# A change to a kernel

A Trainium2 kernel in raw Bass. Each change is traced through the code before it is run; then its result is given, and at the end why.

## The inputs

From the reference program:

~~~python
kernel_name = 'mk_flamingo_gated_d1_seqx_r4_2eb7bf'
~~~

The reference program's inputs, by name, type and shape:

~~~text
x: float32 [16, 256, 512]
ctx_2048: float32 [16, 256, 512]
g_xattn: float32 [1]
g_ffn: float32 [1]
L0_xattn_Wq: float32 [512, 2048]
L0_xattn_Wk: float32 [512, 2048]
L0_xattn_Wv: float32 [512, 2048]
L0_xattn_Wo: float32 [2048, 512]
L0_ffn_w_gate: float32 [2048, 512]
L0_ffn_w_up: float32 [2048, 512]
L0_ffn_w_down: float32 [512, 2048]
L0_ffn_ln_weight: float32 [2048]
~~~

## The kernel

This version passes the check below. Parts that the changes do not touch are left out, as marked.

~~~python
from contextlib import ExitStack
import numpy as np
import concourse.bass as bass
from concourse import mybir
F32 = mybir.dt.float32
F16 = mybir.dt.float16
BF16 = mybir.dt.bfloat16
I32 = mybir.dt.int32
U32 = mybir.dt.uint32
ALU = mybir.AluOpType
ACT = mybir.ActivationFunctionType
AX = mybir.AxisListType
ALL_MAX = bass.bass_isa.ReduceOp.max
ALL_ADD = bass.bass_isa.ReduceOp.add
P = 128
HI, LO = 0, 1
PAIRS = ((HI, HI), (HI, LO), (LO, HI))
LN_EPS, QUANT_EPS, RMS_EPS = 1e-5, 1e-5, 1e-6
QP = 127.0
MAGIC = 1.5 * 2.0 ** 23
EXP_BITS = 0x7F800000
# ... lines 22 to 29 stand in the diff
    HD = P
    NH = HD_ALL // HD
    NT = S // P
    KT = D // P
    Q = 4
    NQ = NH // Q
# ... lines 36 to 38 left out
    with ExitStack() as ctx:
        def sb(name, shape, dt):
            return ctx.enter_context(nc.sbuf_tensor(name, shape, dt))
        def sem(name):
            return ctx.enter_context(nc.semaphore(name))
        w_sb = {n: sb(f"w_{n}", [P, 2, KT * HD_ALL], F16) for n in "kqvo"}
        w_view = {n: w_sb[n][:, :, :].rearrange("p a (t n) -> p a t n", t=KT) for n in "kqv"}
        wo_view = w_sb["o"][:, :, :].rearrange("p a (h n) -> p a h n", h=NH)
        w_f32 = {n: w_sb[n][:, :, :].rearrange("p a n -> p (a n)").bitcast(F32) for n in "kqvo"}
# ... lines 48 to 54 stand in the diff
        resid = sb("resid", [P, NT, D], F32)
        split = sb("split", [P, NT, 2, D], F16)
        QK = sb("QK", [P, 2, 2, 2 * S], F16)
        Pf = sb("Pf", [P, 2, NT, S], F32)
# ... lines 59 to 64 stand in the diff
        wscl = sb("wscl", [P, 4], F32)
        gsb = sb("gsb", [P, 2], F32)
        kqk = sb("kqk", [P, 2], F32)
        cmax = sb("cmax", [P, 4], F32)
        bscl = sb("bscl", [P, 8], F32)
# ... lines 70 to 76 stand in the diff
        ssc = sb("ssc", [P, 2, NT], F32)
        rinv = sb("rinv", [P, 2, NT], F32)
# ... lines 79 to 86 stand in the diff
        gate_in, gate_tanh, konst_a, konst_done = sem("gate_in"), sem("gate_tanh"), sem("konst_a"), sem("konst_done")
        ident_zero, ident_done, power_done = sem("ident_zero"), sem("ident_done"), sem("power_done")
        x_in, c_in, resid_in, x1_out = sem("x_in"), sem("c_in"), sem("resid_in"), sem("x1_out")
        bn_done, mv_done, veps_done, rstd_done, rs_done = (sem(n) for n in ("bn_done", "mv_done", "veps_done", "rstd_done", "rs_done"))
        xn_done, split_hi, split_lo = sem("xn_done"), sem("split_hi"), sem("split_lo")
        cmax_done, call_done, cclip_done, cexp_done, cscl_done = (sem(n) for n in ("cmax_done", "call_done", "cclip_done", "cexp_done", "cscl_done"))
        nscl_done, bscl_done, oscl_done = sem("nscl_done"), sem("bscl_done"), sem("oscl_done")
        turned, turned_out = sem("turned"), sem("turned_out")
        qk_done, qk_hi, qk_lo = sem("qk_done"), sem("qk_hi"), sem("qk_lo")
        v_done, v_hi, v_lo = sem("v_done"), sem("v_hi"), sem("v_lo")
        s_done, mx_done, nb_done, exp_done = sem("s_done"), sem("mx_done"), sem("nb_done"), sem("exp_done")
        ssc_done, rinv_done, p_hi, p_lo = sem("ssc_done"), sem("rinv_done"), sem("p_hi"), sem("p_lo")
        pt_done, pt_out, pv_done, o_hi, o_lo = (sem(n) for n in ("pt_done", "pt_out", "pv_done", "o_hi", "o_lo"))
        y_done, y_out = sem("y_done"), sem("y_out")
        dve_passed, pool_passed = sem("dve_passed"), sem("pool_passed")
        block = ctx.enter_context(nc.Block())
        x_tiles = x.rearrange("b (t p) d -> b p t d", p=P)
        c_tiles = ctxt.rearrange("b (t p) d -> b p t d", p=P)
# ... lines 105 to 113 stand in the diff
        def wait(e, s, v):
            if not isinstance(v, int) or v > 0:
                e.wait_ge(s, v)
        def run(e, head_step, finish):
            def quad(b, k, first_quad=False, last=False):
                for i in range(Q):
                    n = b * NH + k * Q + i
                    head_step(n, b, k, i, first_quad, (not last or first_is_zero(k)))
            def first_is_zero(k):
                return isinstance(k, int) and k == 0
# ... lines 124 to 133 stand in the diff
            finish()
        NALL = NB * NH
        def back(k, i, by):
            if isinstance(k, int) and k == 0:
                return (i - by) % NH
# ... lines 139 to 148 stand in the diff
                sp.dma_start(resid[:, :, :], x_tiles[b]).then_inc(resid_in, 16)
# ... lines 150 to 190 stand in the diff
            def ctxt_max(b):
# ... lines 192 to 209 stand in the diff
                for t in range(NT):
                    wait(act, xn_done, NT * b + t + 1)
                    wait(act, turned, 2 * NT * b - NT + t + 1)
                    nc.scalar.activation(split[:, t, HI, :], xraw[:, t, :], ACT.Copy).then_inc(split_hi, 1)
            def split_c(b):
                for t in range(NT):
                    wait(act, cscl_done, b + 1)
                    wait(act, turned, 2 * NT * b + t + 1)
                    nc.scalar.activation(split[:, t, HI, :], craw[:, t, :], ACT.Copy, scale=cmax[:, 3:4]).then_inc(split_hi, 1)
            def v_unit(u, group):
# ... lines 220 to 246 stand in the diff
                for t in range(NT):
                    last = nc.scalar.activation(Pf[:, i % 2, t, :], Sp[i % 2][:, t * S:(t + 1) * S], ACT.Exp,
                                                bias=nb_[:, i % 2, t:t + 1], scale=bscl[:, 0:1],
                                                accum_out=ssum[:, i % 2, t:t + 1])
                last.then_inc(exp_done, 1)
            def pt_copy(n):
                wait(act, pt_done, n + 1)
                wait(act, pv_done, n)
                nc.scalar.activation(PT[:, :, :, :].rearrange("p a t q -> p (a t q)"), PTp16[:, :], ACT.Copy).then_inc(pt_out, 1)
            def qk_high(n, i):
                wait(act, qk_done, n + 1)
                wait(act, s_done, n - 1)
                nc.scalar.activation(QK[:, i % 2, HI, :], QKp[i % 2][:, :], ACT.Copy, scale=PROJ_SCALE).then_inc(qk_hi, 1)
            def o_high(n, h):
                wait(act, pv_done, n + 1)
                nc.scalar.activation(OT[:, bass.ds(h, 1), HI, :].rearrange("p a q -> p (a q)"), Op[:, 0:S], ACT.Copy,
                                     scale=1.0 / PROB_SCALE).then_inc(o_hi, 1)
            def head_step(n, b, k, i, first_quad, with_v):
                live = lambda lag: not first_quad or i >= lag
                quad0 = isinstance(k, int)
                last_batch = isinstance(b, int) and b == NB - 1
                if i > 0:
                    qk_high(n - 1, i - 1)
# ... lines 270 to 289 stand in the diff
                    o_high(n - 4, NH - 4 + lag)
                    if lag < 2:
                        softmax(n - 2, n % 2)
                    if lag < 3:
# ... lines 294 to 296 left out
        def _(dve):
            def x_stats(b):
                wait(dve, x_in, 16 * (b + 1))
                for t in range(NT):
                    nc.vector.bn_stats(bn[:, t, :], xraw[:, t, :]).then_inc(bn_done, 1)
                for t in range(NT):
                    wait_apart(dve, bn_done, NT * b + t + 1, dve_passed)
                    nc.vector.bn_aggr(mv[:, t, :], bn[:, t, :]).then_inc(mv_done, 1)
                for t in range(NT):
                    wait(dve, mv_done, NT * b + t + 1)
                    nc.vector.tensor_scalar_add(mv[:, t, 1:2], mv[:, t, 1:2], LN_EPS).then_inc(veps_done, 1)
            def norm_x(b):
                for t in range(NT):
                    wait(dve, rstd_done, NT * b + t + 1)
                    nc.vector.tensor_scalar_mul(rstd[:, t, 1:2], rstd[:, t, 0:1], LN_SCALE).then_inc(rs_done, 1)
                for t in range(NT):
# ... lines 313 to 322 stand in the diff
                nc.vector.tensor_scalar(scl.bitcast(I32), exp2.bitcast(I32), -1.0, float((254 + TOP) << 23),
                                        ALU.mult, ALU.add).then_inc(s_done_, 1)
            def ctxt_max(b):
                wait(dve, c_in, 16 * (b + 1))
                nc.vector.tensor_reduce(cmax[:, 0:1], craw[:, :, :], AX.XY, ALU.max, apply_absolute_value=True).then_inc(cmax_done, 1)
            def ctxt_scale(b):
                power_of_two(cmax[:, 1:2], bscl[:, 6:7], cmax[:, 2:3], cmax[:, 3:4],
                             (call_done, cclip_done, cexp_done, cscl_done), b + 1)
            def next_scales(b):
                wait(dve, konst_done, 2)
                wait(dve, cexp_done, b + 1)
                wait(dve, bscl_done, 2 * b)
                nc.vector.tensor_scalar(bscl[:, 3:4], cmax[:, 2:3], kqk[:, 0:1], None, ALU.mult).then_inc(nscl_done, 1)
                nc.vector.tensor_scalar(bscl[:, 5:6], cmax[:, 2:3], kqk[:, 1:2], None, ALU.mult).then_inc(nscl_done, 1)
# ... lines 337 to 340 left out
            def split_c_low(b):
                for t in range(NT):
                    wait(dve, split_hi, 2 * NT * b + NT + t + 1)
                    nc.vector.scalar_tensor_tensor(split[:, t, LO, :], craw[:, t, :], cmax[:, 3:4], split[:, t, HI, :],
                                                   ALU.mult, ALU.subtract).then_inc(split_lo, 1)
            def turn_out(b, which):
                for t in range(NT):
                    wait(dve, turned, 2 * NT * b + which * NT + t + 1)
                    par = b % 2
                    dst = xcT[:, bass.ds(par, 1), which, :, :, t * P:(t + 1) * P].rearrange("p o a k q -> p (o a k) q")
                    nc.vector.tensor_copy(dst, MISC[t][:, :].bitcast(F16).rearrange("p (a q) -> p a q", q=P)).then_inc(turned_out, 1)
            def v_low(u, group):
# ... lines 353 to 389 stand in the diff
            norm_x(0)
            ctxt_scale(0)
# ... lines 392 to 408 stand in the diff
                wait(dve, mx_done, n + 1)
                nc.vector.tensor_scalar(nb_[:, i % 2, :], mx[:, i % 2, :], bscl[:, 1:2], None, ALU.mult).then_inc(nb_done, 1)
            def probabilities(n, i):
                wait(dve, exp_done, n + 1)
# ... lines 413 to 421 left out
                for t in range(NT):
                    last = nc.vector.scalar_tensor_tensor(Ps[:, i % 2, LO, t, :], Pf[:, i % 2, t, :], rinv[:, i % 2, t:t + 1],
                                                          Ps[:, i % 2, HI, t, :], ALU.mult, ALU.subtract)
                last.then_inc(p_lo, 1)
            def qk_low(n, i):
                wait(dve, qk_hi, n + 1)
                nc.vector.scalar_tensor_tensor(QK[:, i % 2, LO, :], QKp[i % 2][:, :], PROJ_SCALE, QK[:, i % 2, HI, :],
                                               ALU.mult, ALU.subtract).then_inc(qk_lo, 1)
            def o_low(n, h):
                wait(dve, o_hi, n + 1)
                at = lambda part: OT[:, bass.ds(h, 1), part, :].rearrange("p a q -> p (a q)")
                nc.vector.scalar_tensor_tensor(at(LO), Op[:, 0:S], 1.0 / PROB_SCALE, at(HI), ALU.mult, ALU.subtract).then_inc(o_lo, 1)
            def output(b):
                wait(dve, resid_in, 16 * (b + 1))
                for t in range(NT):
                    wait(dve, y_done, NT * b + t + 1)
                    nc.vector.scalar_tensor_tensor(resid[:, t, :], MISC[t][:, :], bscl[:, 2:3], resid[:, t, :],
                                                   ALU.mult, ALU.add).then_inc(y_out, 1)
# ... lines 440 to 445 stand in the diff
                if live(4):
                    o_low(n - 4, back(k, i, 4))
                if live(2):
                    probabilities(n - 2, i)
                if live(1):
                    if quad0 and i == 1:
# ... lines 452 to 482 stand in the diff
                    o_low(n - 4, NH - 4 + lag)
                    if lag < 2:
                        probabilities(n - 2, n % 2)
                    if lag < 1:
                        row_max(n - 1, (n - 1) % 2)
                output(NB - 1)
# ... lines 489 to 508 stand in the diff
                for kt in range(KT):
                    for pw, pm in PAIRS:
                        last = nc.tensor.matmul(
                            QKp[i % 2][:, side * S:(side + 1) * S],
                            w[:, pw, kt, bass.ds(h * P, P)],
                            xcT[:, bass.ds(par, 1), side, pm, kt, :].rearrange("p a q -> p (a q)"),
                            start=(kt == 0 and (pw, pm) == PAIRS[0]), stop=(kt == KT - 1 and (pw, pm) == PAIRS[-1]))
                return last
            def v_tiles(u, b, group, tenant):
# ... lines 518 to 536 left out
            def turn_probs(n, i):
                wait(pe, p_lo, n + 1)
                wait(pe, pt_out, n)
                for part in (HI, LO):
                    for kt in range(NT):
                        for t in range(NT):
                            at = (part * NT + kt) * S + t * P
                            last = nc.tensor.transpose(PTp16[:, at:at + P], Ps[:, i % 2, part, t, kt * P:(kt + 1) * P], ident[:, :])
                last.then_inc(pt_done, 1)
            def values(n, h):
                wait(pe, pt_out, n + 1)
                wait(pe, o_lo, n)
                for kt in range(NT):
                    for pv, pp in PAIRS:
                        last = nc.tensor.matmul(Op[:, 0:S], V[:, pv, kt, bass.ds(h * P, P)], PT[:, pp, kt, :],
# ... lines 552 to 558 stand in the diff
                    for h in range(NH):
                        for po, pw in PAIRS:
                            last = nc.tensor.matmul(MISC[t][:, :], OT[:, h, po, t * P:(t + 1) * P], wo_view[:, pw, h, :],
# ... lines 562 to 571 stand in the diff
                quad0 = isinstance(k, int)
                last_batch = isinstance(b, int) and b == NB - 1
# ... lines 574 to 601 stand in the diff
                    turn_probs(n - 3, (n - 3) % 2)
                    if lag < 1:
                        scores(n - 1, (n - 1) % 2)
                    values(n - 3, NH - 3 + lag)
                output(NB - 1, (v_lo, NT * (NB * NQ - 1)))
            run(pe, head_step, finish)
def feed_forward(nc, x1, gate, w_gate, w_up, w_down, ln_weight, out):
    T, D = x1.shape
# ... lines 610 to 612 left out
    CH = 512
    NC = I // CH
    GROUP = 8
    XS = 6
    assert (KD, NC, KI) == (4, 4, 16) and TILES % 2 == 0
    with ExitStack() as ctx:
        def sb(name, shape, dt):
            return ctx.enter_context(nc.sbuf_tensor(name, shape, dt))
        def sem(name):
            return ctx.enter_context(nc.semaphore(name))
# ... lines 623 to 636 left out
        junk = sb("junk", [P, 2, CH], BF16)
        hq = sb("hq", [P, 2, I], BF16)
        hT = sb("hT", [P, KI, P], BF16)
        ident = sb("identb", [P, P], BF16)
        cst = sb("cst", [P, 3], F32)
        xdq = sb("xdq", [P, 2, 2], F32)
        gsb = sb("gsb2", [P, 2], F32)
# ... lines 644 to 652 left out
        wsum_done, wpart_done, wtot_done, wmean_done, winv_done, wdq_done = (sem(n) for n in (
# ... lines 654 to 661 left out
        h_turned, hT_done, y_done, y_out, stored = (sem(n) for n in ("h_turned", "hT_done", "fy_done", "fy_out", "stored"))
        block = ctx.enter_context(nc.Block())
        w_dram = [w_gate.rearrange("(t p) n -> p t n", p=P), w_up.rearrange("(t p) n -> p t n", p=P),
# ... lines 665 to 671 left out
        def wait(e, s, v):
            if not isinstance(v, int) or v > 0:
                e.wait_ge(s, v)
# ... lines 675 to 732 left out
                nc.gpsimd.tensor_tensor(xst[:, i, 8:9], xst[:, i, 15:16], cst[:, 1:2], ALU.pow).then_inc(xs_done["rstd"], 1)
# ... lines 734 to 741 left out
                nc.gpsimd.tensor_tensor(hst[:, i, 10:11], hst[:, i, 9:10], cst[:, 1:2], ALU.pow).then_inc(hs_done["rstd"], 1)
# ... lines 743 to 837 left out
        def _(dve):
            def weight_stats(j):
                dve.wait_ge(nat_in[j], 16)
                nc.vector.tensor_reduce(wsum[:, j, :], nat[:, j % 2, :].rearrange("p (a n) -> p a n", a=KI), AX.X, ALU.add,
                                        apply_absolute_value=True).then_inc(wsum_done, 1)
                dve.wait_ge(wsum_done, j + 1)
                nc.vector.tensor_reduce(wst[:, j, 0:1], wsum[:, j, :], AX.X, ALU.add).then_inc(wpart_done, 1)
            def weight_scale(j):
                dve.wait_ge(wtot_done, j + 1)
                nc.vector.tensor_scalar(wst[:, j, 2:3], wst[:, j, 1:2], 1.0 / (I * D), QUANT_EPS, ALU.mult, ALU.max).then_inc(wmean_done, 1)
                dve.wait_ge(wmean_done, j + 1)
                nc.vector.reciprocal(wst[:, j, 3:4], wst[:, j, 2:3]).then_inc(winv_done, 1)
                if j == 2:
                    dve.wait_ge(gate_tanh, 1)
                    nc.vector.tensor_scalar(wst[:, j, 4:5], wst[:, j, 2:3], gsb[:, 1:2], 1.0 / QP, ALU.mult, ALU.mult).then_inc(wdq_done, 1)
                else:
                    nc.vector.tensor_scalar_mul(wst[:, j, 4:5], wst[:, j, 2:3], 1.0 / QP).then_inc(wdq_done, 1)
# ... lines 855 to 865 left out
            def x_stats(t, i):
                S_ = xs_done
                col = lambda a: xst[:, i, a:a + 1]
                slot = x1t[:, bass.ds(t % XS, 1), :].rearrange("p a d -> p (a d)")
                wait(dve, x1_in, 16 * (t + 1))
                nc.vector.bn_stats(xst[:, i, 0:6], slot).then_inc(S_["bn"], 1)
# ... lines 872 to 893 left out
                nc.vector.tensor_scalar(col(12), col(11), col(8), QP, ALU.mult, ALU.mult).then_inc(S_["scale"], 1)
# ... lines 895 to 931 left out
                nc.vector.tensor_scalar(col(14), col(13), col(10), QP, ALU.mult, ALU.mult).then_inc(S_["scale"], 1)
# ... lines 933 to 1062 left out
def program(nc, x, ctxt, g_xattn, g_ffn, wq, wk, wv, wo, w_gate, w_up, w_down, ln_weight, out):
    NB, S, D = x.shape
# ... lines 1065 to 1082 left out
~~~

## The check

Each version is built for the chip and then run in the instruction-level simulator with its race detector on. The run must end, and the outputs must be finite and agree with the reference within bounds. A version can fail by a data race, a semaphore race, a deadlock, NaN or inf, wrong values, a read of memory that it has not written, or a refusal by the build. The simulator fills memory that was never written with NaN and refuses most reads of bytes that still belong to an earlier tile.

## Change 1, to the kernel above

~~~diff
--- before.py
+++ after.py
@@ -22,8 +22,10 @@
 TOP = 14
 LN_SCALE = 2.0 ** 11
 PROJ_SCALE = 2.0 ** -24
+V_SCALE = 2.0 ** -19
 PROB_SCALE = 2.0 ** 14
 TINY = 1e-30
+NORM_FLOOR = 2.0 ** -50
 def attention(nc, x, ctxt, gate, wq, wk, wv, wo, x1):
     NB, S, D = x.shape
     HD_ALL = wq.shape[1]
@@ -48,7 +50,7 @@
         VO = sb("VO", [P, 2, 2 * NT * HD_ALL], F16)
         V = VO[:, 0, :].rearrange("p (a t n) -> p a t n", a=2, t=NT)
         OT = VO[:, 1, :].rearrange("p (h a q) -> p h a q", h=NH, a=2)
-        vo_f32 = VO[:, :, :].rearrange("p a n -> p (a n)").bitcast(F32)
+        OT_f32 = VO[:, 1, :].bitcast(F32)
         xcT = sb("xcT", [P, 2, 2, 2, KT, S], F16)
         xraw = sb("xraw", [P, NT, D], F32)
         craw = sb("craw", [P, NT, D], F32)
@@ -59,6 +61,7 @@
         Ps = sb("Ps", [P, 2, 2, NT, S], F16)
         PT = sb("PT", [P, 2, NT, S], F16)
         ident = sb("ident", [P, P], F16)
+        wpart = sb("wpart", [P, 4, 4], F32)
         wmax = sb("wmax", [P, 4], F32)
         wall = sb("wall", [P, 4], F32)
         wexp = sb("wexp", [P, 4], F32)
@@ -70,7 +73,7 @@
         bn = sb("bn", [P, NT, 6], F32)
         mv = sb("mv", [P, NT, 2], F32)
         rstd = sb("rstd", [P, NT, 2], F32)
-        power = sb("power", [P, 1], F32)
+        power = sb("power", [P, 2], F32)
         mx = sb("mx", [P, 2, NT], F32)
         nb_ = sb("nb_", [P, 2, NT], F32)
         ssum = sb("ssum", [P, 2, NT], F32)
@@ -79,8 +82,10 @@
         ps = [ctx.enter_context(nc.psum_tensor(f"ps{i}", [P, 512], F32)) for i in range(8)]
         QKp, Sp, PTp, Op, MISC = ps[0:2], ps[2:4], ps[4], ps[5], ps[6:8]
         PTp16 = PTp[:, :].bitcast(F16)
-        w_in = {n: sem(f"w_in_{n}") for n in "kqvo"}
-        wo_half_in = sem("wo_half_in")
+        w_in = {n: [sem(f"w_in_{n}{c}") for c in range(4)] for n in "vkq"}
+        wo_in = [sem(f"wo_in{slot}") for slot in range(2)]
+        wpart_done, wsq_done, wtot_done = sem("wpart_done"), sem("wsq_done"), sem("wtot_done")
+        wo_scaled, wo_hi, wo_lo = sem("wo_scaled"), sem("wo_hi"), sem("wo_lo")
         wmax_done, wall_done, wscl_done = sem("wmax_done"), sem("wall_done"), sem("wscl_done")
         wclip_done, wexp_done = sem("wclip_done"), sem("wexp_done")
         whi_done, wlo_done = sem("whi_done"), sem("wlo_done")
@@ -105,9 +110,17 @@
         x1_tiles = x1.rearrange("b (t p) d -> b p t d", p=P)
         w_dram = {n: w.rearrange("(t p) n -> p t n", p=P) for n, w in (("k", wk), ("q", wq), ("v", wv))}
         wo_dram = wo.rearrange("(h p) n -> p h n", p=P)
-        w_stage = {"k": w_f32["o"], "v": w_f32["q"], "q": vo_f32, "o": w_f32["o"]}
-        ORDER = "kvqo"
-        HALF = NH // 2
+        ORDER = "vkqo"
+        CHUNKS, CW = 4, KT * 512
+        STAGE = {"v": "o", "k": "q", "q": "o"}
+        def staged(n, c):
+            return w_f32[STAGE[n]][:, c * CW:(c + 1) * CW].rearrange("p (t n) -> p t n", t=KT)
+        def split_of(n, part, c):
+            return w_view[n][:, part, :, c * 512:(c + 1) * 512]
+        def wo_slot(s):
+            return OT_f32[:, (s % 2) * CW:(s % 2 + 1) * CW]
+        def wo_split(part, c):
+            return w_sb["o"][:, part, c * CW:(c + 1) * CW]
         def wait_apart(e, s, v, passed):
             wait(e, s, v)
             e.sem_inc(passed, 1)
@@ -124,10 +137,13 @@
             quad(0, 0, first_quad=True)
             with e.Fori(1, NQ) as k:
                 quad(0, k)
-            with e.Fori(1, NB - 1) as b:
+            with e.Fori(1, NB - 2) as b:
                 quad(b, 0)
                 with e.Fori(1, NQ) as k:
                     quad(b, k)
+            quad(NB - 2, 0)
+            with e.Fori(1, NQ) as k:
+                quad(NB - 2, k)
             quad(NB - 1, 0, last=True)
             with e.Fori(1, NQ) as k:
                 quad(NB - 1, k, last=True)
@@ -139,10 +155,13 @@
             return k * Q + (i - by)
         @block.sync
         def _(sp):
-            def load_raw(b):
+            def load_x(b):
+                wait(sp, split_lo, 2 * NT * b - NT)
+                wait(sp, split_hi, 2 * NT * b - NT)
+                sp.dma_start(xraw[:, :, :], x_tiles[b]).then_inc(x_in, 16)
+            def load_c(b):
                 wait(sp, split_lo, 2 * NT * b)
                 wait(sp, split_hi, 2 * NT * b)
-                sp.dma_start(xraw[:, :, :], x_tiles[b]).then_inc(x_in, 16)
                 sp.dma_start(craw[:, :, :], c_tiles[b]).then_inc(c_in, 16)
             def load_resid(b):
                 wait(sp, x1_out, 16 * b)
@@ -150,41 +169,54 @@
             def store_x1(b):
                 wait(sp, y_out, NT * (b + 1))
                 sp.dma_start(x1_tiles[b], resid[:, :, :]).then_inc(x1_out, 16)
+            def load_weight(n):
+                for c in range(CHUNKS):
+                    if n == "q":
+                        sp.wait_ge(whi_done, c + 1)
+                        sp.wait_ge(wlo_done, c + 1)
+                    sp.dma_start(staged(n, c), w_dram[n][:, :, c * 512:(c + 1) * 512]).then_inc(w_in[n][c], 16)
+            load_x(0)
+            load_c(0)
             sp.dma_start(gsb[:, 0:1], gate.rearrange("(a n) -> a n", a=1).to_broadcast([P, 1])).then_inc(gate_in, 16)
-            load_raw(0)
-            for n in ORDER[:3]:
-                sp.dma_start(w_stage[n].rearrange("p (t n) -> p t n", t=KT), w_dram[n]).then_inc(w_in[n], 16)
-            load_resid(0)
-            sp.wait_ge(whi_done, 1)
-            sp.wait_ge(wlo_done, 1)
-            sp.dma_start(w_stage["o"].rearrange("p (h n) -> p h n", h=NH), wo_dram).then_inc(w_in["o"], 16)
-            for half in range(2):
-                sp.wait_ge(whi_done, 3 + half)
-                sp.wait_ge(wlo_done, 3 + half)
-                sp.wait_ge(wmax_done, 4)
-                sp.dma_start(vo_f32[:, 4096:8192].rearrange("p (h n) -> p h n", h=HALF),
-                             wo_dram[:, half * HALF:(half + 1) * HALF, :]).then_inc(wo_half_in, 16)
-            load_raw(1)
-            with sp.Fori(1, NB - 1) as b:
-                load_raw(b + 1)
+            for n in "vkq":
+                load_weight(n)
+            load_x(1)
+            for s in range(2 * CHUNKS):
+                if 2 <= s < 6:
+                    sp.wait_ge(wsq_done, CHUNKS + s - 1)
+                elif s >= 6:
+                    sp.wait_ge(wo_lo, s - 5)
+                c = s % CHUNKS
+                sp.dma_start(wo_slot(s).rearrange("p (h n) -> p h n", h=Q), wo_dram[:, c * Q:(c + 1) * Q, :]).then_inc(wo_in[s % 2], 16)
+                if s == 3:
+                    load_c(1)
+                    load_resid(0)
+            load_x(2)
+            load_c(2)
+            with sp.Fori(1, NB - 2) as b:
+                load_x(b + 2)
+                load_c(b + 2)
                 store_x1(b - 1)
                 load_resid(b)
-            store_x1(NB - 2)
-            load_resid(NB - 1)
+            for b in (NB - 2, NB - 1):
+                store_x1(b - 1)
+                load_resid(b)
             store_x1(NB - 1)
             sp.wait_ge(x1_out, 16 * NB)
         @block.gpsimd
         def _(pool):
             nc.gpsimd.memset(ident[:, :], 0.0).then_inc(ident_zero, 1)
-            nc.gpsimd.memset(power[:, :], -0.5).then_inc(power_done, 1)
+            nc.gpsimd.memset(power[:, 0:1], -0.5).then_inc(power_done, 1)
+            nc.gpsimd.memset(power[:, 1:2], 0.5).then_inc(power_done, 1)
             pool.wait_ge(ident_zero, 1)
             nc.gpsimd.affine_select(out=ident[:, :], in_=ident[:, :], compare_op=ALU.not_equal, fill=1.0, base=0,
                                     pattern=[[-1, P]], channel_multiplier=1).then_inc(ident_done, 1)
-            pool.wait_ge(power_done, 1)
-            def normalise(b):
+            pool.wait_ge(power_done, 2)
+            def x_rstd(b):
                 for t in range(NT):
                     wait(pool, veps_done, NT * b + t + 1)
-                    nc.gpsimd.tensor_tensor(rstd[:, t, 0:1], mv[:, t, 1:2], power[:, :], ALU.pow).then_inc(rstd_done, 1)
+                    nc.gpsimd.tensor_tensor(rstd[:, t, 0:1], mv[:, t, 1:2], power[:, 0:1], ALU.pow).then_inc(rstd_done, 1)
+            def split_x_low(b):
                 for t in range(NT):
                     wait(pool, split_hi, 2 * NT * b + t + 1)
                     nc.gpsimd.tensor_tensor(split[:, t, LO, :], xraw[:, t, :], split[:, t, HI, :], ALU.subtract).then_inc(split_lo, 1)
@@ -192,18 +224,37 @@
                 wait(pool, cexp_done, b)
                 wait_apart(pool, cmax_done, b + 1, pool_passed)
                 nc.gpsimd.partition_all_reduce(cmax[:, 1:2], cmax[:, 0:1], P, ALL_MAX).then_inc(call_done, 1)
-            def weight_max(j):
+            def weight_bound(j):
                 pool.wait_ge(wmax_done, j + 1)
-                nc.gpsimd.partition_all_reduce(wall[:, j:j + 1], wmax[:, j:j + 1], P, ALL_MAX).then_inc(wall_done, 1)
+                if ORDER[j] in "kq":
+                    nc.gpsimd.partition_all_reduce(wall[:, j:j + 1], wmax[:, j:j + 1], P, ALL_MAX).then_inc(wall_done, 1)
+                else:
+                    nc.gpsimd.partition_all_reduce(wmax[:, j:j + 1], wmax[:, j:j + 1], P, ALL_ADD).then_inc(wtot_done, 1)
+                    pool.wait_ge(wtot_done, j // 3 + 1)
+                    nc.gpsimd.tensor_tensor(wall[:, j:j + 1], wmax[:, j:j + 1], power[:, 1:2], ALU.pow).then_inc(wall_done, 1)
+            def wo_low(c):
+                pool.wait_ge(wo_hi, c + 1)
+                nc.gpsimd.tensor_tensor(wo_split(LO, c), wo_slot(c), wo_split(HI, c), ALU.subtract).then_inc(wo_lo, 1)
+            def for_next(b, second):
+                split_x_low(b + 1)
+                ctxt_max(b + 1)
+                if second:
+                    x_rstd(b + 2)
             ctxt_max(0)
-            normalise(0)
+            x_rstd(0)
+            split_x_low(0)
             for j in range(4):
-                weight_max(j)
+                weight_bound(j)
+            x_rstd(1)
+            wo_low(0)
+            split_x_low(1)
+            for c in range(1, CHUNKS):
+                wo_low(c)
             ctxt_max(1)
-            normalise(1)
-            with pool.Fori(1, NB - 1) as b:
-                ctxt_max(b + 1)
-                normalise(b + 1)
+            x_rstd(2)
+            with pool.Fori(1, NB - 2) as b:
+                for_next(b, True)
+            for_next(NB - 2, False)
         @block.scalar
         def _(act):
             def split_x(b):
@@ -220,27 +271,47 @@
                 for t in range(NT):
                     wait(act, v_done, NT * u + t + 1)
                     nc.scalar.activation(V[:, HI, t, bass.ds(group * 512, 512)], MISC[t][:, :], ACT.Copy,
-                                         scale=PROJ_SCALE).then_inc(v_hi, 1)
-            def split_weight(j):
+                                         scale=V_SCALE).then_inc(v_hi, 1)
+            def weight_squares(j, c, junk, junk_free):
                 n = ORDER[j]
+                if n == "o":
+                    act.wait_ge(wo_in[c % 2], 16 * (c // 2 + 1))
+                else:
+                    act.wait_ge(w_in[n][c], 16)
+                if junk_free:
+                    act.wait_ge(wsq_done, junk_free)
+                src = wo_slot(c) if n == "o" else w_f32[STAGE[n]][:, c * CW:(c + 1) * CW]
+                nc.scalar.activation(junk, src, ACT.Square, accum_out=wpart[:, j, c:c + 1]).then_inc(wsq_done, 1)
+            def split_weight(j, c):
                 act.wait_ge(wscl_done, j + 1)
-                if n == "o":
-                    for half in range(2):
-                        act.wait_ge(wo_half_in, 16 * (half + 1))
-                        nc.scalar.activation(w_sb["o"][:, HI, half * 4096:(half + 1) * 4096], vo_f32[:, 4096:8192], ACT.Copy,
-                                             scale=wscl[:, j:j + 1]).then_inc(whi_done, 1)
-                else:
-                    if n == "q":
-                        act.wait_ge(wlo_done, 2)
-                    nc.scalar.activation(w_sb[n][:, HI, :], w_stage[n], ACT.Copy, scale=wscl[:, j:j + 1]).then_inc(whi_done, 1)
+                if j == 2:
+                    act.wait_ge(wlo_done, 2 * CHUNKS)
+                nc.scalar.activation(split_of(ORDER[j], HI, c), staged(ORDER[j], c), ACT.Copy, scale=wscl[:, j:j + 1]).then_inc(whi_done, 1)
+            def split_wo(c):
+                s = CHUNKS + c
+                act.wait_ge(wo_in[s % 2], 16 * (s // 2 + 1))
+                act.wait_ge(wscl_done, 4)
+                nc.scalar.activation(wo_slot(s), wo_slot(s), ACT.Copy, scale=wscl[:, 3:4]).then_inc(wo_scaled, 1)
+                act.wait_ge(wo_scaled, c + 1)
+                act.wait_ge(wlo_done, 3 * CHUNKS)
+                nc.scalar.activation(wo_split(HI, c), wo_slot(s), ACT.Copy).then_inc(wo_hi, 1)
+            split_x(0)
+            weight_squares(0, 0, w_sb["v"][:, HI, 0:CW].bitcast(BF16), 0)
+            split_c(0)
+            for c in range(1, CHUNKS):
+                weight_squares(0, c, w_sb["v"][:, HI, c * CW:(c + 1) * CW].bitcast(BF16), 0)
             act.wait_ge(gate_in, 16)
             nc.scalar.activation(gsb[:, 1:2], gsb[:, 0:1], ACT.Tanh).then_inc(gate_tanh, 1)
-            split_x(0)
-            split_c(0)
-            for j in range(4):
-                split_weight(j)
+            for c in range(CHUNKS):
+                split_weight(0, c)
             for u in range(3):
                 v_unit(u, u)
+            for c in range(CHUNKS):
+                split_weight(1, c)
+            for c in range(CHUNKS):
+                weight_squares(3, c, Ps[:, :, :, :, :].rearrange("p b a t k -> p (b a t k)").bitcast(BF16), CHUNKS + c if c else 0)
+            for c in range(CHUNKS):
+                split_weight(2, c)
             def softmax(n, i):
                 wait(act, nb_done, n + 1)
                 wait(act, p_lo, n - 1)
@@ -270,20 +341,23 @@
                 if live(4):
                     if i == 0 and not quad0:
                         wait(act, y_done, NT * b)
+                        if isinstance(b, int) and b == 0:
+                            act.wait_ge(wo_lo, CHUNKS)
                     o_high(n - 4, back(k, i, 4))
                 if live(2):
                     softmax(n - 2, i % 2)
                 if live(3):
                     pt_copy(n - 3)
+                if quad0 and i == 3 and not last_batch:
+                    split_c(b + 1)
                 if i == 3:
                     qk_high(n, i)
                     if with_v:
                         v_unit(b * NQ + k + 3, 3 if quad0 else k - 1)
-                if quad0 and not last_batch:
-                    if i == 1:
-                        split_x(b + 1)
-                    if i == 2:
-                        split_c(b + 1)
+                if first_quad:
+                    split_wo(i)
+                if quad0 and i == 0 and not last_batch:
+                    split_x(b + 1)
             def finish():
                 for lag in range(LAG + 1):
                     n = NALL + lag
@@ -313,10 +387,10 @@
                     wait(dve, rs_done, NT * b + t + 1)
                     nc.vector.tensor_scalar(xraw[:, t, :], xraw[:, t, :], mv[:, t, 0:1], rstd[:, t, 1:2],
                                             ALU.subtract, ALU.mult).then_inc(xn_done, 1)
-            def power_of_two(src, clipped, exp2, scl, sems, count):
+            def power_of_two(src, clipped, exp2, scl, sems, count, floor=TINY):
                 all_done, clip_done, e_done, s_done_ = sems
                 wait(dve, all_done, count)
-                nc.vector.tensor_scalar_max(clipped, src, TINY).then_inc(clip_done, 1)
+                nc.vector.tensor_scalar_max(clipped, src, floor).then_inc(clip_done, 1)
                 wait(dve, clip_done, count)
                 nc.vector.tensor_scalar(exp2.bitcast(I32), clipped.bitcast(I32), EXP_BITS, None, ALU.bitwise_and).then_inc(e_done, 1)
                 wait(dve, e_done, count)
@@ -353,37 +427,37 @@
                 for t in range(NT):
                     wait(dve, v_hi, NT * u + t + 1)
                     cols = bass.ds(group * 512, 512)
-                    nc.vector.scalar_tensor_tensor(V[:, LO, t, cols], MISC[t][:, :], PROJ_SCALE, V[:, HI, t, cols],
+                    nc.vector.scalar_tensor_tensor(V[:, LO, t, cols], MISC[t][:, :], V_SCALE, V[:, HI, t, cols],
                                                    ALU.mult, ALU.subtract).then_inc(v_lo, 1)
-            def weight_max(j):
+            def weight_max(j, c):
                 n = ORDER[j]
-                dve.wait_ge(w_in[n], 16)
-                nc.vector.tensor_reduce(wmax[:, j:j + 1], w_stage[n], AX.X, ALU.max, apply_absolute_value=True).then_inc(wmax_done, 1)
+                dve.wait_ge(w_in[n][c], 16)
+                nc.vector.tensor_reduce(wpart[:, j, c:c + 1], w_f32[STAGE[n]][:, c * CW:(c + 1) * CW], AX.X, ALU.max,
+                                        apply_absolute_value=True).then_inc(wpart_done, 1)
             def weight_scale(j):
+                by_max = ORDER[j] in "kq"
+                if by_max:
+                    dve.wait_ge(wpart_done, j * CHUNKS)
+                else:
+                    dve.wait_ge(wsq_done, (j // 3 + 1) * CHUNKS)
+                nc.vector.tensor_reduce(wmax[:, j:j + 1], wpart[:, j, :], AX.X, ALU.max if by_max else ALU.add).then_inc(wmax_done, 1)
                 power_of_two(wall[:, j:j + 1], bscl[:, 7:8], wexp[:, j:j + 1], wscl[:, j:j + 1],
-                             (wall_done, wclip_done, wexp_done, wscl_done), j + 1)
-            def split_weight_low(j):
+                             (wall_done, wclip_done, wexp_done, wscl_done), j + 1, TINY if by_max else NORM_FLOOR)
+            def split_weight_low(j, c):
                 n = ORDER[j]
-                if n == "o":
-                    for half in range(2):
-                        dve.wait_ge(whi_done, j + half + 1)
-                        cols = slice(half * 4096, (half + 1) * 4096)
-                        nc.vector.scalar_tensor_tensor(w_sb["o"][:, LO, cols], vo_f32[:, 4096:8192], wscl[:, j:j + 1],
-                                                       w_sb["o"][:, HI, cols], ALU.mult, ALU.subtract).then_inc(wlo_done, 1)
-                else:
-                    dve.wait_ge(whi_done, j + 1)
-                    nc.vector.scalar_tensor_tensor(w_sb[n][:, LO, :], w_stage[n], wscl[:, j:j + 1], w_sb[n][:, HI, :],
-                                                   ALU.mult, ALU.subtract).then_inc(wlo_done, 1)
+                dve.wait_ge(whi_done, CHUNKS * j + c + 1)
+                nc.vector.scalar_tensor_tensor(split_of(n, LO, c), staged(n, c), wscl[:, j:j + 1], split_of(n, HI, c),
+                                               ALU.mult, ALU.subtract).then_inc(wlo_done, 1)
             def constants():
                 dve.wait_ge(wexp_done, 4)
-                ik, iv, iq, io = range(4)
+                ik, iv, iq, io = (ORDER.index(n) for n in "kvqo")
                 nc.vector.tensor_scalar(kqk[:, 0:1], wexp[:, iq:iq + 1], wexp[:, ik:ik + 1], None, ALU.mult).then_inc(konst_a, 1)
                 nc.vector.tensor_scalar(kqk[:, 1:2], wexp[:, iv:iv + 1], wexp[:, io:io + 1], None, ALU.mult).then_inc(konst_a, 1)
                 dve.wait_ge(konst_a, 2)
                 dve.wait_ge(gate_tanh, 1)
                 nc.vector.tensor_scalar_mul(kqk[:, 0:1], kqk[:, 0:1],
                                             SCALE * 2.0 ** (-3 * TOP) / LN_SCALE / PROJ_SCALE ** 2).then_inc(konst_done, 1)
-                nc.vector.tensor_scalar(kqk[:, 1:2], kqk[:, 1:2], gsb[:, 1:2], 2.0 ** (-3 * TOP) / PROJ_SCALE,
+                nc.vector.tensor_scalar(kqk[:, 1:2], kqk[:, 1:2], gsb[:, 1:2], 2.0 ** (-3 * TOP) / V_SCALE,
                                         ALU.mult, ALU.mult).then_inc(konst_done, 1)
             ctxt_max(0)
             x_stats(0)
@@ -392,17 +466,21 @@
             turn_out(0, 0)
             split_c_low(0)
             turn_out(0, 1)
-            for j in range(3):
-                weight_max(j)
-                weight_scale(j)
-                split_weight_low(j)
-            weight_max(3)
-            weight_scale(3)
-            constants()
-            next_scales(0)
-            split_weight_low(3)
-            for u in range(3):
-                v_low(u, u)
+            weight_scale(0)
+            for c in range(CHUNKS):
+                split_weight_low(0, c)
+            v_low(0, 0)
+            for c in range(CHUNKS):
+                weight_max(1, c)
+            weight_scale(1)
+            v_low(1, 1)
+            for c in range(CHUNKS):
+                weight_max(2, c)
+            weight_scale(2)
+            v_low(2, 2)
+            for c in range(CHUNKS):
+                split_weight_low(1, c)
+            split_weight_low(2, 0)
             def row_max(n, i):
                 wait(dve, s_done, n + 1)
                 nc.vector.tensor_reduce(mx[:, i % 2, :], Sp[i % 2][:, :].rearrange("p (t k) -> p t k", t=NT), AX.X, ALU.max).then_inc(mx_done, 1)
@@ -440,6 +518,7 @@
             def head_step(n, b, k, i, first_quad, with_v):
                 live = lambda lag: not first_quad or i >= lag
                 quad0 = isinstance(k, int)
+                second = not (isinstance(b, int) and b >= NB - 2)
                 last_batch = isinstance(b, int) and b == NB - 1
                 if i > 0:
                     qk_low(n - 1, i - 1)
@@ -452,31 +531,38 @@
                         take_score_scale(b)
                         dve.wait_ge(bscl_done, 2 * b + 2)
                     row_max(n - 1, (i - 1) % 2)
+                if first_quad:
+                    if i == 0:
+                        weight_scale(3)
+                        constants()
+                        next_scales(0)
+                        x_stats(1)
+                        norm_x(1)
+                    if i < 3:
+                        split_weight_low(2, i + 1)
+                if quad0 and i == 2 and not last_batch:
+                    turn_out(b + 1, 0)
+                if quad0 and i == 3:
+                    if not last_batch:
+                        ctxt_max(b + 1)
+                        if second:
+                            x_stats(b + 2)
+                        ctxt_scale(b + 1)
+                        split_c_low(b + 1)
+                        if second:
+                            norm_x(b + 2)
+                    if not first_quad:
+                        output(b - 1)
+                    wait(dve, y_out, NT * b)
+                    nc.vector.tensor_copy(bscl[:, 2:3], bscl[:, 5:6]).then_inc(oscl_done, 1)
+                    if not last_batch:
+                        wait(dve, oscl_done, b + 1)
+                        next_scales(b + 1)
+                        turn_out(b + 1, 1)
                 if i == 3:
                     qk_low(n, i)
-                if i == 3:
-                    if quad0:
-                        if not first_quad:
-                            output(b - 1)
-                        wait(dve, y_out, NT * b)
-                        nc.vector.tensor_copy(bscl[:, 2:3], bscl[:, 5:6]).then_inc(oscl_done, 1)
-                        if not last_batch:
-                            wait(dve, oscl_done, b + 1)
-                            next_scales(b + 1)
                     if with_v:
                         v_low(b * NQ + k + 3, 3 if quad0 else k - 1)
-                if quad0 and not last_batch:
-                    if i == 0:
-                        ctxt_max(b + 1)
-                        x_stats(b + 1)
-                    if i == 1:
-                        norm_x(b + 1)
-                        ctxt_scale(b + 1)
-                    if i == 2:
-                        turn_out(b + 1, 0)
-                        split_c_low(b + 1)
-                    if i == 3:
-                        turn_out(b + 1, 1)
             def finish():
                 for lag in range(LAG + 1):
                     n = NALL + lag
@@ -489,20 +575,16 @@
             run(dve, head_step, finish)
         @block.tensor
         def _(pe):
-            def turn(b, which, ahead=False):
-                for t in range(NT):
-                    wait(pe, split_lo, 2 * NT * b + which * NT + t + 1)
-                    wait(pe, split_hi, 2 * NT * b + which * NT + t + 1)
-                    if not ahead:
-                        wait(pe, v_lo, NT * ((b - 1) * NQ + 2 + which) + t + 1)
-                    elif which == 1:
-                        wait(pe, turned_out, 2 * NT * b + t + 1)
-                    out = MISC[t][:, :].bitcast(F16)
-                    for part in (HI, LO):
-                        for kt in range(KT):
-                            last = nc.tensor.transpose(out[:, (part * KT + kt) * P:(part * KT + kt + 1) * P],
-                                                       split[:, t, part, kt * P:(kt + 1) * P], ident[:, :])
-                    last.then_inc(turned, 1)
+            def turn(b, which, t, tenant):
+                wait(pe, split_lo, 2 * NT * b + which * NT + t + 1)
+                wait(pe, split_hi, 2 * NT * b + which * NT + t + 1)
+                wait(pe, tenant[0], tenant[1] + t + 1)
+                out = MISC[t][:, :].bitcast(F16)
+                for part in (HI, LO):
+                    for kt in range(KT):
+                        last = nc.tensor.transpose(out[:, (part * KT + kt) * P:(part * KT + kt + 1) * P],
+                                                   split[:, t, part, kt * P:(kt + 1) * P], ident[:, :])
+                last.then_inc(turned, 1)
             def project(n, b, h, i, side):
                 w = w_view["qk"[side]]
                 par = b % 2
@@ -552,7 +634,7 @@
                                                 start=(kt == 0 and (pv, pp) == PAIRS[0]), stop=(kt == NT - 1 and (pv, pp) == PAIRS[-1]))
                 last.then_inc(pv_done, 1)
             def output(b, tenant):
-                pe.wait_ge(wlo_done, 5)
+                pe.wait_ge(wo_lo, CHUNKS)
                 wait(pe, o_lo, NH * (b + 1))
                 for t in range(NT):
                     wait(pe, tenant[0], tenant[1] + t + 1)
@@ -562,10 +644,12 @@
                                                     start=(h == 0 and (po, pw) == PAIRS[0]), stop=(h == NH - 1 and (po, pw) == PAIRS[-1]))
                     last.then_inc(y_done, 1)
             pe.wait_ge(ident_done, 1)
-            turn(0, 0, ahead=True)
-            turn(0, 1, ahead=True)
-            pe.wait_ge(wlo_done, 3)
+            for t in range(NT):
+                turn(0, 0, t, (split_lo, 0))
+            for t in range(NT):
+                turn(0, 1, t, (turned_out, 0))
             for u in range(3):
+                pe.wait_ge(wlo_done, u + 1)
                 v_tiles(u, 0, u, (turned_out, NT) if u == 0 else (v_lo, NT * (u - 1)))
             def head_step(n, b, k, i, first_quad, with_v):
                 live = lambda lag: not first_quad or i >= lag
@@ -574,28 +658,37 @@
                 h = k * Q + i
                 if quad0 and i == 0:
                     wait(pe, turned_out, 2 * NT * (b + 1))
+                if isinstance(b, int) and b == 0 and i == 0:
+                    pe.wait_ge(wlo_done, 2 * CHUNKS + (1 if first_quad else CHUNKS))
                 wait(pe, qk_lo, n - 1)
                 project(n, b, h, i, 0)
                 if live(3):
                     turn_probs(n - 3, (i + 1) % 2)
                 if live(1):
                     scores(n - 1, (i + 1) % 2)
-                project(n, b, h, i, 1).then_inc(qk_done, 1)
-                if quad0 and i == 2 and not last_batch:
-                    turn(b + 1, 0)
-                if i == 3:
+                if quad0 and i == 3:
+                    if not first_quad:
+                        output(b - 1, (v_lo, NT * (b * NQ + 2)) if last_batch else (turned_out, 2 * NT * (b + 1)))
+                    tenant = (turned_out, 2 * NT) if first_quad else (y_out, NT * (b - 1))
+                    if not last_batch:
+                        turn(b + 1, 1, 0, tenant)
+                    project(n, b, h, i, 1).then_inc(qk_done, 1)
+                    if not last_batch:
+                        turn(b + 1, 1, 1, tenant)
+                else:
+                    project(n, b, h, i, 1).then_inc(qk_done, 1)
+                if live(3):
+                    values(n - 3, back(k, i, 3))
+                if quad0 and i == 1 and not last_batch:
+                    for t in range(NT):
+                        turn(b + 1, 0, t, (v_lo, NT * (b * NQ + 2)))
+                if i == 3 and with_v:
+                    u = b * NQ + k + 3
                     if quad0:
-                        if not first_quad:
-                            output(b - 1, (v_lo, NT * (b * NQ + 2)) if last_batch else (turned_out, 2 * NT * (b + 1)))
-                        v_tiles(b * NQ + k + 3, b, 3, (turned_out, 2 * NT) if first_quad else (y_out, NT * (b - 1)))
-                        if not last_batch:
-                            turn(b + 1, 1)
-                    elif with_v:
-                        u = b * NQ + k + 3
+                        v_tiles(u, b, 3, tenant if last_batch else (turned_out, 2 * NT * (b + 1) + NT))
+                    else:
                         wait(pe, turned_out, 2 * NT * (b + 2))
                         v_tiles(u, b + 1, k - 1, (v_lo, NT * (u - 1)))
-                if live(3):
-                    values(n - 3, back(k, i, 3))
             def finish():
                 for lag in range(LAG):
                     n = NALL + lag
~~~

### Trace

1. Hunks in order.
- Constants: `V_SCALE`, `NORM_FLOOR`.
- `OT_f32`, an fp32 view of half 1 of `VO`, replaces `vo_f32`.
- `wpart` [P,4,4] is new and `power` grows to [P,2].
- Semaphores: `w_in` per chunk, `wo_in` per slot, plus `wpart_done`, `wsq_done`, `wtot_done`, `wo_scaled`, `wo_hi`, `wo_lo`.
- Staging: order "vkqo", v and q staged in `w_sb["o"]`, k in `w_sb["q"]`, wo in two slots of `OT_f32`.
- `run`: batch NB-2 is peeled.
- Sync: x and ctxt loads split, weights chunked, eight wo loads.
- Pool: norms by add and pow, `wo_low`, x rstd one batch further ahead.
- Scalar: `weight_squares`, chunked `split_weight`, `split_wo(i)` in the first quad, `split_x`/`split_c` moved.
- Vector: chunked `weight_max` and low splits, `weight_scale(3)` and `split_weight_low(2, i + 1)` moved into the first quad.
- Tensor: `turn` per tile, waits on `wlo_done` and `wo_lo`, `turn` and `output` moved.

2. Shapes. The feed-forward assert gives KD=4, and the old staging slice 4096:8192 fits NT=2, S=256, NH=16, HD_ALL=2048. CW is 4*512=2048. `w_f32[...]` has 8192 fp32, four chunks. `OT_f32` has 8192/2=4096 fp32, exactly two slots. `Ps` flattened is 2*2*2*256=2048, equal to a chunk.

3. Space in bytes per partition. `w_sb` 131072, `VO` 32768, `xcT` 16384; seven buffers of 4096 (`xraw`, `craw`, `resid`, `split`, `QK`, `Pf`, `Ps`) 28672; `PT` 2048; `ident` 256. The sum is 211200. The Trainium skill's SBUF page gives about 208 KiB usable. The remaining small tensors are about twenty of 8 to 64 bytes, well below the about 1,600 that are left. It fits.

4. Is the v staging safe? `weight_squares(0, c, ...)` writes junk into `w_sb["v"]` HI. `split_weight(0, c)` overwrites it after `act.wait_ge(wscl_done, j + 1)`; that follows `weight_scale(0)`, which waits `wsq_done` 4. Closed. The q load of chunk c over staged v waits `whi_done` and `wlo_done` c+1, so the readers of that chunk have finished. Closed.

5. Is k in `w_sb["q"]` still needed when q is split? `if j == 2: act.wait_ge(wlo_done, 2 * CHUNKS)` waits for 8: v gives 4, k gives 4. Closed.

6. The wo slots. s=2 waits `wsq_done` 5, s=3 waits 6, s=4 waits 7, s=5 waits 8; s=6 waits `wo_lo` 1, s=7 waits 2. Slot 0 at s=4 was last read by square 2, which is `wsq_done` 7. The `wo_in[0]` values are 16, 32, 48, 64, and each next load follows the reader that waited for the previous value. No increments mix.

7. Can a ctxt low split satisfy the PE wait meant for an x low split? `split_lo` comes from Pool for x and Vector for ctxt. `split_c_low(b + 1)` is behind `turn_out(b + 1, 0)` in the Vector stream, which waits for both x turns, each of which waited for its x low split. Closed.

8. Progress through the prologue. Scalar: splits of x and ctxt, v squares, v splits, `v_unit` 0..2, k splits, wo squares, q splits 0..3. Vector: `split_weight_low(0, 0..3)`, `v_low(0)`, k maxima, `v_low(1)`, q maxima, `v_low(2)`, `split_weight_low(1, 0..3)`, `split_weight_low(2, 0)`. The k splits wait `wscl_done` 2 and the q splits `wscl_done` 3 and `wlo_done` 8, all reached by Vector without needing later Scalar work. At the end of the prologue `whi_done`=12 and `wlo_done`=4+4+1=9.

9. PE at the first head waits `2 * CHUNKS + 1` = 9, met. It projects head 0 and gives `qk_done` 1.

10. Scalar at the first quad, i=0. `if i > 0: qk_high(n - 1, i - 1)` is skipped; `live(4)`, `live(2)`, `live(3)` are false; the i==3 branches are skipped. Then `if first_quad: split_wo(i)` runs `split_wo(0)`. Its waits:
- `act.wait_ge(wo_in[s % 2], ...)` with s=4 is 48; sync issues it after `wsq_done` 7, met.
- `act.wait_ge(wscl_done, 4)` comes from Vector's `weight_scale(3)` at i=0, reachable with Pool's `weight_bound(3)`.
- `act.wait_ge(wo_scaled, c + 1)` is its own increment, met.
- `act.wait_ge(wlo_done, 3 * CHUNKS)` is 12.

11. Who brings `wlo_done` from 9 to 12 before Scalar moves on? The only incrementer is `split_weight_low` on Vector. In the first quad, `if i < 3: split_weight_low(2, i + 1)` runs one chunk per head:
- i=0: chunk 1, needing `whi_done` 10, met; `wlo_done`=10.
- i=1: chunk 2 would give 11.
- i=2: chunk 3 would give 12.

12. What stands before chunk 2 in the Vector stream? At i=0 it runs `weight_scale(3)`, `constants()`, `next_scales(0)`, `x_stats(1)` and `norm_x(1)`; `x_in` 32 comes from `load_x(1)`, and Pool's `x_rstd(1)` stands before `wo_low(0)`. So head 0 finishes. Head 1 begins with `if i > 0: qk_low(n - 1, i - 1)`, that is `qk_low(0, 0)`, whose first line is `wait(dve, qk_hi, n + 1)` = 1.

13. Who gives `qk_hi` 1? Only Scalar's `qk_high`. `qk_high(0, 0)` is the first line of Scalar's head 1, after the whole of head 0, `split_wo(0)` included. No `qk_high` is in the prologue, and head 0 reaches none.

14. The cycle: Scalar in `split_wo(0)` waits for `wlo_done` 12; Vector at head 1 holds it at 10 and waits for `qk_hi` 1; that increment is behind the Scalar wait. Both are single in-order streams per the Trainium skill's tensor-engine page (ACT/DVE strict FIFO), and a blocked wait is not passed by later work. Timing plays no part.

15. Could the wait guard be looser than it looks? `first_quad` is true in `quad(0, 0, first_quad=True)` for every i, and `split_wo` is a plain call with a constant 12. Nothing else increments `wlo_done`; the wo halves that used to do so are gone. The cycle stands.

16. Remaining places, briefly. `V_SCALE` is divided out in `constants()`. The pow operand `power[:, 1:2]` is written before `pool.wait_ge(power_done, 2)`. `wo_low` on Pool touches only SBUF. None of these fails before the cycle.

17. Weighing. Operands and space show no refusal, and accesses before the cycle close by named waits. The circular wait between `wlo_done` 12 and `qk_hi` 1 is met on every schedule at the first head of batch 0. The forecast is a hang.

Verdict before the run: it deadlocks (chance of passing: 3 in 100).

### Result

The version deadlocked.

~~~text
DeadlockException: Deadlock detected!
simulate(): machine quiescent with 50 timeline(s) still parked — deadlock:
  core 0 I-1327: parked on SemWait { wait: SyncWait { sync_type: semaphore, id: 157, ant_name: Some("qk_hi"), wait_mode: sem_ge_imm, wait_value: Some(1), wait_reg: None }, receive_overhead_ns: 7 }
  core 0 I-192: parked on SemWait { wait: SyncWait { sync_type: semaphore, id: 118, ant_name: Some("wo_hi"), wait_mode: sem_ge_imm, wait_value: Some(1), wait_reg: None }, receive_overhead_ns: 35 }
  core 0 I-2845: parked on SemWait { wait: SyncWait { sync_type: semaphore, id: 158, ant_name: Some("qk_lo"), wait_mode: sem_ge_imm, wait_value: Some(1), wait_reg: None }, receive_overhead_ns: 29 }
[cut]
~~~

## Trying a fix

Step 14 found this: I-1327 is parked on `qk_hi` 1 and I-192 on `wo_hi` 1. Vector must reach `wlo_done` 12 before its first `qk_low`. Likewise `split_wo(3)` must precede `split_c(1)`: Pool's `ctxt_max(1)`, feeding `cscl_done` 2, stands behind `wo_low(3)`.

~~~diff
--- before.py
+++ after.py
@@ -349,4 +349,6 @@
                 if live(3):
                     pt_copy(n - 3)
+                if first_quad:
+                    split_wo(i)
                 if quad0 and i == 3 and not last_batch:
                     split_c(b + 1)
@@ -355,6 +357,4 @@
                     if with_v:
                         v_unit(b * NQ + k + 3, 3 if quad0 else k - 1)
-                if first_quad:
-                    split_wo(i)
                 if quad0 and i == 0 and not last_batch:
                     split_x(b + 1)
@@ -539,6 +539,7 @@
                         x_stats(1)
                         norm_x(1)
-                    if i < 3:
-                        split_weight_low(2, i + 1)
+                    if i == 0:
+                        for c in range(1, CHUNKS):
+                            split_weight_low(2, c)
                 if quad0 and i == 2 and not last_batch:
                     turn_out(b + 1, 0)
~~~

The low splits need only `whi_done` 12, given in Scalar's prologue, so `wlo_done` reaches 12 in head 0. At head 3 `split_wo(3)` needs `wo_lo` 2 through the slot load, then frees Pool for `ctxt_max(1)` and `x_rstd(2)`. Counts and space do not change. The remaining risk is a race or wrong values after batch 0, or a hidden wait in left-out lines; a pass is likelier. Chance of passing: 82 in 100.

The patched version passed the check.

The run confirms that both orders close: Vector gives `wlo_done` 12 in head 0, and Scalar runs `split_wo(3)` before `split_c(1)`. No run tested either move alone, and the patched version was not run on a chip. The patch cures the fault and gives up the spread of one low split per head. "Must precede" is too strong: Pool's `ctxt_max(1)` and `x_rstd(2)` could instead go ahead of `wo_low(3)`. The first "must" binds only while `split_wo(0)`, with its wait for 12, stands in Scalar's head 0. Step 14 named the wait on `qk_hi`; the instruction numbers and the wait on `wo_hi` come from the message, whose printed lines do not show Scalar's wait. The code leaves `wlo_done` 12 for it.

## Why change 1 failed

A wait closes a cycle when its missing increments stand, in another in-order stream, behind work that only the waiting stream's later steps release. The rule comes from the code's streams and the message. Before the change, Scalar and Vector finished every weight split ahead of the first head, and Pool had no `wo_low` before its `ctxt_max(1)`. A chip would hang too: the Trainium skill's page on debugging hangs names unsatisfiable semaphore waits as a cause.

The trace in hindsight. The forecast was right. Steps 10 to 14 decided it, and they hold. The result settles that Vector finished head 0 (step 12) and that Pool passed `x_rstd(1)` and stands at `wo_low(0)`. Step 16 kept the remaining places brief and left out the later cycle through Pool's `ctxt_max(1)` and `wo_low(3)`; its words "None of these fails before the cycle" still hold. No run reached that second cycle; it is read from the code.

To carry over. When a wait for a count, or an increment that it needs, is moved into a step of a software pipeline, list in which step of the other engine each remaining increment is issued, and check that none stands behind a wait met only by a later step of the waiting engine. Do the same for work queued behind it on a third engine, here Pool.
